# Residual seeding and split evacuation of the last output block in the raw adapter and LoRA kernel

A Trainium2 kernel in raw Bass, reviewed for correctness before it was run.

## The reference

~~~python
import numpy as np
import jax
import jax.numpy as jnp
def _softmax(x, axis=-1):
    return jax.nn.softmax(x, axis=axis)
def _gelu(x):
    return jax.nn.gelu(x, approximate=True)
def _silu(x):
    return jax.nn.silu(x)
def _sigmoid(x):
    return jax.nn.sigmoid(x)
def _layernorm(x, axis=-1, eps=1e-05):
    m = jnp.mean(x, axis=axis, keepdims=True)
    v = jnp.var(x, axis=axis, keepdims=True)
    return (x - m) / jnp.sqrt(v + eps)
def _scatter_add(tgt, idx, src, axis=0):
    return tgt.at[idx].add(src)
def _segment_sum(src, seg, n):
    return jax.ops.segment_sum(src, seg, n)
kernel_name = 'mk_adaln_ffn_d1_seqx_r8_a91e5d'
def setup_inputs(seed: int=0):
    np.random.seed(seed)
    _w = jnp.asarray
    def _rec_inputs():
        import jax
        import jax.numpy as jnp
        _rk = jax.random.key(seed)
        x = -7.109e-05 + 0.9999 * jax.random.normal(jax.random.fold_in(_rk, 1), (8, 128, 512), jnp.float32)
        _lenS = 128 - jax.random.randint(jax.random.fold_in(_rk, 7), (8,), 0, max(1, 128 // 4) + 1, jnp.int32)
        _lenS2 = 128 - jax.random.randint(jax.random.fold_in(_rk, 8), (8,), 0, max(1, 128 // 4) + 1, jnp.int32)
        itok_B_1_14 = jax.random.randint(jax.random.fold_in(_rk, 11), (8,), 1, 15, jnp.int32)
        return (x, itok_B_1_14)
    x, itok_B_1_14 = _rec_inputs()
    def _L0_cond_setup():
        import jax, jax.numpy as jnp
        import numpy as np
        B, S, D_IN = (8, 256, 512)
        A, D_OUT = (16, 512)
        key = jax.random.key(seed)
        k1, k2, k3 = jax.random.split(key, 3)
        x = jax.random.normal(k1, (B, S, D_IN), dtype=jnp.float32)
        weight = jax.random.normal(k2, (A, D_OUT, D_IN), dtype=jnp.float32) * 0.02
        adapter_ids = jax.random.randint(k3, (B,), 0, A, dtype=jnp.int64)
        return {'x': x, 'weight': weight, 'adapter_ids': adapter_ids}
    _L0_cond_all = _L0_cond_setup()
    _L0_cond_in = {k: v for k, v in _L0_cond_all.items() if k in ('weight',)}
    del _L0_cond_all
    def _L0_ffn_setup():
        import jax, jax.numpy as jnp
        import numpy as np
        IMAGE_START_POS = 34
        Q_START = IMAGE_START_POS + 72 + 1
        Q_END = -1
        LORA_ALPHA = 32
        LORA_RANK = 16
        SCALING = LORA_ALPHA / LORA_RANK
        key = jax.random.key(seed)
        ks = jax.random.split(key, 7)
        B_, S, D, O, E, R = (4, 256, 512, 512, 8, LORA_RANK)
        s = 0.02
        return {'x': jax.random.normal(ks[0], (B_, S, D), jnp.float32), 'W': jax.random.normal(ks[1], (O, D), jnp.float32) * s, 'b': jax.random.normal(ks[2], (O,), jnp.float32) * s, 'A': jax.random.normal(ks[3], (E, R, D), jnp.float32) * s, 'B': jax.random.normal(ks[4], (E, O, R), jnp.float32) * s, 'router_W': jax.random.normal(ks[5], (E, D), jnp.float32) * s, 'router_b': jax.random.normal(ks[6], (E,), jnp.float32) * s}
    _L0_ffn_all = _L0_ffn_setup()
    _L0_ffn_in = {k: v for k, v in _L0_ffn_all.items() if k in ('W', 'b', 'A', 'B', 'router_W', 'router_b')}
    del _L0_ffn_all
    return {'x': x, 'itok_B_1_14': itok_B_1_14, 'L0_cond_weight': _L0_cond_in['weight'], 'L0_ffn_W': _L0_ffn_in['W'], 'L0_ffn_b': _L0_ffn_in['b'], 'L0_ffn_A': _L0_ffn_in['A'], 'L0_ffn_B': _L0_ffn_in['B'], 'L0_ffn_router_W': _L0_ffn_in['router_W'], 'L0_ffn_router_b': _L0_ffn_in['router_b']}
def reference(x, itok_B_1_14, L0_cond_weight, L0_ffn_W, L0_ffn_b, L0_ffn_A, L0_ffn_B, L0_ffn_router_W, L0_ffn_router_b):
    import jax
    import jax.numpy as jnp
    def _L0_cond_ref(x, weight, adapter_ids):
        import jax, jax.numpy as jnp
        import numpy as np
        B, S, D_IN = (8, 256, 512)
        A, D_OUT = (16, 512)
        w = weight[adapter_ids]
        return jnp.einsum('bij,bkj->bik', x, w)
    def _L0_ffn_ref(x, W, b, A, B, router_W, router_b):
        import jax, jax.numpy as jnp
        import numpy as np
        IMAGE_START_POS = 34
        Q_START = IMAGE_START_POS + 72 + 1
        Q_END = -1
        LORA_ALPHA = 32
        LORA_RANK = 16
        SCALING = LORA_ALPHA / LORA_RANK
        x_q = x[:, Q_START:Q_END, :]
        q = x_q.mean(axis=1)
        logits = q @ router_W.T + router_b
        routing = jax.nn.softmax(logits, axis=-1)
        base = x @ W.T + b
        t = jnp.einsum('bsd,erd->bser', x, A)
        lora = jnp.einsum('bser,eor,be->bso', t, B, routing) * SCALING
        return base + lora
    x = x + _L0_ffn_ref(_L0_cond_ref(x, L0_cond_weight, itok_B_1_14), L0_ffn_W, L0_ffn_b, L0_ffn_A, L0_ffn_B, L0_ffn_router_W, L0_ffn_router_b)
    return x
_drawn_inputs = setup_inputs
def setup_inputs(seed=0):
    import zlib
    import numpy as np
    out = dict(_drawn_inputs(seed))
    spreads = {}
    factors = {'L0_ffn_b': 2.909,
     'L0_ffn_A': 4.662,
     'L0_ffn_B': 4.658,
     'L0_ffn_router_W': 8.0,
     'L0_ffn_router_b': 8.0}
    for name, (base, spread) in spreads.items():
        noise = np.random.default_rng([zlib.crc32(name.encode()), seed]).standard_normal(out[name].shape)
        drawn = base * np.exp(spread * noise) if base else spread * noise
        out[name] = jnp.asarray(drawn.astype(out[name].dtype))
    for name, factor in factors.items():
        out[name] = (out[name] * factor).astype(out[name].dtype)
    return out
~~~

## The kernel before

This version passed the check below.

~~~python
from contextlib import ExitStack
import concourse.bass as bass
from concourse import mybir
P = 128
F32 = mybir.dt.float32
F32R = mybir.dt.float32r
BF16 = mybir.dt.bfloat16
ALU = mybir.AluOpType
ACT = mybir.ActivationFunctionType
AX = mybir.AxisListType
Q_START, Q_END = 107, 127
LORA_SCALE = 2.0
CONSTS = 44
def adapter_lora_kernel(nc, xT0, xT, ids, wcT, rest0, rest1, rest2, rest3, out):
    _, _, _, C, S = xT.shape
    ALONE = xT0.shape[0]
    PAIRS = xT.shape[0] + ALONE // 2
    B = 2 * PAIRS
    D = C * P
    NADAPT = wcT.shape[0]
    E = (CONSTS - C) // (C + 1)
    R = P // E
    FIRST = CONSTS + 2 * D
    SECOND = FIRST + 2 * D
    THIRD = SECOND + 2 * D
    N2 = 2 * S
    G4 = 4
    GROUPS = B // G4
    LAST = GROUPS - 1
    RAW = 4
    WARM_UPS = 11
    A_PART = 1
    W_PART = [0, 2, 3, 4]
    T = 32
    NT = P // T
    assert S == P and C == 4 and B == 8 and RAW == G4 == ALONE
    with ExitStack() as ctx:
        def sb(name, shape, dt=F32):
            return ctx.enter_context(nc.sbuf_tensor(name, shape, dt))
        def psum(name):
            return ctx.enter_context(nc.psum_tensor(name, [P, D], F32))
        def sem(name):
            return ctx.enter_context(nc.semaphore(name))
        xT_raw = sb("xT_raw", [P, B, C, S])
        wc_raw = sb("wc_raw", [P, B, C, D])
        rest_raw = sb("rest_raw", [P, THIRD])
        xT_hi = [sb(f"xT_hi{n}", [P, C, S], F32R) for n in range(2)]
        xT_lo = [sb(f"xT_lo{n}", [P, C, S], F32R) for n in range(2)]
        wc_hi = [sb(f"wc_hi{n}", [P, C, D], F32R) for n in range(2)]
        wc_lo = [sb(f"wc_lo{n}", [P, C, D], F32R) for n in range(2)]
        az_hi = sb("az_hi", [P, C + 1, C, P], F32R)
        az_lo = sb("az_lo", [P, C + 1, C, P], F32R)
        b_hi = sb("b_hi", [P, D], F32R)
        b_lo = sb("b_lo", [P, D], F32R)
        ones = sb("ones", [P, P])
        mask = sb("mask", [P, E])
        warm = sb("warm", [P, D], BF16)
        junk = sb("junk", [P, 1])
        yT_hi = [sb(f"yT_hi{g}", [P, C, G4, S], F32R) for g in range(GROUPS)]
        yT_lo = [sb(f"yT_lo{g}", [P, C, G4, S], F32R) for g in range(GROUPS)]
        q = sb("q", [P, G4, C])
        prod = sb("prod", [P, G4, C, E])
        part = sb("part", [P, G4, E])
        logit = sb("logit", [P, G4, E])
        nmax = sb("nmax", [P, G4])
        expd = sb("expd", [P, G4, E])
        esum = sb("esum", [P, G4])
        rsum = sb("rsum", [P, G4])
        picked = sb("picked", [P, G4, E])
        rout = sb("rout", [P, G4])
        tsT_hi = sb("tsT_hi", [P, G4, S], F32R)
        tsT_lo = sb("tsT_lo", [P, G4, S], F32R)
        y_turn, yT_raw = ([wc_raw[:, RAW - 2 + n].rearrange("p c o -> p (c o)")[:, D * m:D * (m + 1)]
                           .rearrange("p (k c s) -> p k c s", k=NT, c=C) for m in range(G4)] for n in range(2))
        o_sb = wc_raw[:, 0:2].rearrange("p a c o -> p (a c o)").rearrange("p (g c b s) -> p g c b s", g=PAIRS, c=C, b=2)
        ps_y = psum("ps_y")
        ps_yT = psum("ps_yT")
        ps_t = psum("ps_t")
        ps_l = psum("ps_l")
        ps_o = [psum(f"ps_o{c}") for c in range(C)]
        rw = rest_raw[:, 0:C * E]
        rbias = rest_raw[:, C * E:C * E + E]
        bias = rest_raw[:, C * E + E:CONSTS]
        az_at = [CONSTS + D, CONSTS, FIRST, SECOND, SECOND + D]
        az_raw = [rest_raw[:, n:n + D] for n in az_at]
        b_raw = rest_raw[:, FIRST + D:SECOND]
        x_in = [sem(f"x{b}_in") for b in range(ALONE)] + [sem(f"x_pair{g}_in") for g in range(ALONE // 2, PAIRS)]
        wc_in = [[sem(f"wc{b}_in{n}") for n in range(2)] for b in range(B)]
        rest_in = [sem(f"rest{n}_in") for n in range(4)]
        stored = [sem(f"stored{c}") for c in range(C)]
        last_stored = [sem(f"last_stored{n}") for n in range(C + 2)]
        warm_ready = sem("warm_ready")
        mask_set = sem("mask_set")
        mask_ready = sem("mask_ready")
        ones_ready = sem("ones_ready")
        az_hi_ready = sem("az_hi_ready")
        az_lo_ready = sem("az_lo_ready")
        b_hi_ready = sem("b_hi_ready")
        b_lo_ready = sem("b_lo_ready")
        xT_hi_ready = sem("xT_hi_ready")
        xT_lo_ready = sem("xT_lo_ready")
        wc_hi_ready = sem("wc_hi_ready")
        wc_lo_ready = sem("wc_lo_ready")
        y_done = sem("y_done")
        y_turned = sem("y_turned")
        yT_in = [[sem(f"yT{b}_in{n}") for n in range(2)] for b in range(RAW, B)]
        yT_done = sem("yT_done")
        yT_hi_ready = sem("yT_hi_ready")
        yT_lo_ready = sem("yT_lo_ready")
        q_ready = sem("q_ready")
        prod_ready = sem("prod_ready")
        part_ready = sem("part_ready")
        logit_done = sem("logit_done")
        logit_ready = sem("logit_ready")
        nmax_ready = sem("nmax_ready")
        exp_ready = sem("exp_ready")
        rsum_ready = sem("rsum_ready")
        rout_ready = sem("rout_ready")
        t_done = sem("t_done")
        tsT_hi_ready = sem("tsT_hi_ready")
        tsT_lo_ready = sem("tsT_lo_ready")
        o_done = [sem(f"o_done{c}") for c in range(C)]
        o_ready = [sem(f"o_ready{c}") for c in range(C)]
        last_pair_done = sem("last_pair_done")
        last_half_ready = [sem(f"last_half_ready{i}") for i in range(2)]
        HALF = C // 2
        def flat(t):
            return t.rearrange("p c s -> p (c s)")
        def per_chunk(t):
            return t.rearrange("p (c s) -> p c s", c=C)
        def half_of(h):
            return slice(HALF * h, HALF * (h + 1))
        def x_arrived(b):
            return x_in[b if b < ALONE else b // 2 + ALONE // 2]
        def yT_bank(b):
            return ps_yT if b % 2 else ps_y
        def y_bank(b):
            return ps_yT if b >= RAW and b % 2 else ps_y
        def yT_home(quads, b):
            return quads[b // G4][:, :, b % G4, :]
        def pairs_of(g, c):
            first = g * G4 // 2
            return slice(first, first + (1 if g == LAST and c == C - 1 else 2))
        def halves_split(b, h):
            return 2 * (b - RAW) + h + 1
        def move_blocks(queue, b, parts=range(NT)):
            queue.wait_ge(y_turned, b - RAW + 1)
            for n in parts:
                queue.dma_start(yT_raw[b % G4][:, n].rearrange("p c s -> p (c s)"),
                                y_turn[b % G4][n * T:(n + 1) * T].rearrange("p k c s -> p k (c s)"))\
                    .then_inc(yT_in[b - RAW][n // HALF], 16)
        def store_last_half(queue, i):
            queue.wait_ge(last_half_ready[i], 1)
            queue.dma_start(out[PAIRS - 1, :, C - 1, i * S:(i + 1) * S], o_sb[:, PAIRS - 1, C - 1, i])\
                .then_inc(last_stored[C + i], 16)
        block = ctx.enter_context(nc.Block())
        @block.sync
        def _(sp):
            _, a = nc.values_load_multi_w_load_instructions(
                ids, engines=[mybir.EngineType.SP], min_val=0, max_val=NADAPT - 1,
                skip_runtime_bounds_check_because="each load of an adapter checks its own address against the table")
            def load_wc(b, h):
                sp.dma_start(wc_raw[:, b, half_of(h), :].rearrange("p c o -> p (c o)"),
                             wcT[bass.ds(a[b], 1), h].rearrange("a p c o -> (a p) (c o)"))\
                    .then_inc(wc_in[b][h], 16)
            def load_x(b):
                sp.dma_start(flat(xT_raw[:, b]), xT0[b]).then_inc(x_arrived(b), 16)
            def load_x_pair(g):
                sp.dma_start(xT_raw[:, 2 * g:2 * g + 2].rearrange("p b c s -> p (b c s)"),
                             xT[g - ALONE // 2].rearrange("p b c s -> p (b c s)")).then_inc(x_arrived(2 * g), 16)
            def load_rest(n, rest, cols):
                sp.dma_start(rest_raw[:, cols], rest).then_inc(rest_in[n], 16)
            load_wc(0, 0)
            load_wc(0, 1)
            load_x(1)
            load_wc(1, 0)
            load_wc(1, 1)
            load_x(2)
            load_wc(2, 0)
            load_wc(2, 1)
            load_x(3)
            load_wc(3, 0)
            load_wc(3, 1)
            load_rest(0, rest0, slice(CONSTS + D, FIRST))
            load_rest(1, rest1, slice(0, CONSTS + D))
            load_rest(2, rest2, slice(FIRST, SECOND))
            for g in range(ALONE // 2, PAIRS):
                load_x_pair(g)
                for b in (2 * g, 2 * g + 1):
                    load_wc(b, 0)
                    load_wc(b, 1)
                    if b == RAW:
                        load_rest(3, rest3, slice(SECOND, THIRD))
            def store(g, c, landed):
                pairs = pairs_of(g, c)
                sp.wait_ge(o_ready[c], g + 1)
                sp.dma_start(out[pairs, :, c].rearrange("g p m -> p g m"),
                             o_sb[:, pairs, c].rearrange("p g b s -> p g (b s)")).then_inc(landed, 16)
            for b in range(RAW, B):
                move_blocks(sp, b, range(HALF))
            for c in range(C):
                store(0, c, stored[c])
            for c in range(C):
                store(LAST, c, last_stored[c])
            store_last_half(sp, 0)
            for c in range(C):
                sp.wait_ge(stored[c], 16)
            for n in range(C + 2):
                sp.wait_ge(last_stored[n], 16)
        @block.gpsimd
        def _(pool):
            nc.gpsimd.memset(mask[:], LORA_SCALE).then_inc(mask_set, 1)
            nc.gpsimd.memset(ones[:], 1.0).then_inc(ones_ready, 1)
            pool.wait_ge(mask_set, 1)
            nc.gpsimd.affine_select(out=mask[:], in_=mask[:], compare_op=ALU.is_ge, fill=0.0, base=0,
                                    pattern=[[-R, E]], channel_multiplier=1).then_inc(mask_set, 1)
            pool.wait_ge(mask_set, 2)
            nc.gpsimd.affine_select(out=mask[:], in_=mask[:], compare_op=ALU.is_ge, fill=0.0, base=R - 1,
                                    pattern=[[R, E]], channel_multiplier=-1).then_inc(mask_ready, 1)
            for b in range(RAW, B):
                move_blocks(pool, b, range(HALF, NT))
        @block.scalar
        def _(act):
            copy = nc.scalar.copy
            def hi_az(n):
                act.wait_ge(rest_in[(0, 1, 2, 3, 3)[n]], 16)
                copy(flat(az_hi[:, n]), az_raw[n]).then_inc(az_hi_ready, 1)
            def hi_b():
                act.wait_ge(rest_in[2], 16)
                copy(b_hi[:], b_raw).then_inc(b_hi_ready, 1)
            def hi_yT(b):
                if b < RAW:
                    act.wait_ge(yT_done, b + 1)
                    copy(yT_home(yT_hi, b), per_chunk(yT_bank(b)[:])).then_inc(yT_hi_ready, 1)
                else:
                    for n in range(2):
                        act.wait_ge(yT_in[b - RAW][n], 16 * HALF)
                    copy(yT_home(yT_hi, b).rearrange("p c (n s) -> p c n s", n=NT),
                         yT_raw[b % G4].rearrange("p n c s -> p c n s")).then_inc(yT_hi_ready, 1)
            def hi_x(b):
                act.wait_ge(x_arrived(b), 16)
                copy(flat(xT_hi[b % 2]), flat(xT_raw[:, b])).then_inc(xT_hi_ready, 1)
            def hi_wc(b):
                for h in range(2):
                    act.wait_ge(wc_in[b][h], 16)
                    copy(flat(wc_hi[b % 2][:, half_of(h), :]), flat(wc_raw[:, b, half_of(h), :]))\
                        .then_inc(wc_hi_ready, 1)
            def exponent(g):
                act.wait_ge(nmax_ready, g + 1)
                for i in range(G4):
                    nc.scalar.activation(expd[:, i, :], logit[:, i, :], ACT.Exp, bias=nmax[:, i:i + 1], scale=1.0,
                                         accum_out=esum[:, i:i + 1]).then_inc(exp_ready, 1)
            def hi_tsT(g):
                act.wait_ge(rout_ready, G4 * (g + 1))
                act.wait_ge(t_done, g + 1)
                for i in range(G4):
                    nc.scalar.activation(tsT_hi[:, i, :], ps_t[:, i * S:(i + 1) * S], ACT.Copy,
                                         scale=rout[:, i:i + 1]).then_inc(tsT_hi_ready, 1)
            act.wait_ge(mask_ready, 1)
            act.dma_start(flat(xT_raw[:, 0]), xT0[0]).then_inc(x_arrived(0), 16)
            act.wait_ge(warm_ready, 1)
            nc.scalar.activation(junk[:], warm[:, 0:1], ACT.Exp)
            hi_yT(0)
            hi_yT(1)
            hi_yT(2)
            hi_az(0)
            hi_az(1)
            hi_yT(3)
            hi_az(2)
            hi_b()
            hi_x(4)
            hi_wc(4)
            exponent(0)
            hi_x(5)
            hi_wc(5)
            hi_az(3)
            hi_az(4)
            act.wait_ge(y_done, 5 - RAW)
            hi_x(6)
            hi_wc(6)
            act.wait_ge(y_done, 6 - RAW)
            hi_x(7)
            hi_wc(7)
            hi_tsT(0)
            hi_yT(4)
            hi_yT(5)
            hi_yT(6)
            hi_yT(7)
            exponent(LAST)
            hi_tsT(LAST)
            store_last_half(act, 1)
        @block.vector
        def _(dve):
            tt = nc.vector.tensor_tensor
            stt = nc.vector.scalar_tensor_tensor
            def lo_az(n):
                dve.wait_ge(az_hi_ready, n + 1)
                tt(flat(az_lo[:, n]), az_raw[n], flat(az_hi[:, n]).bitcast(F32), ALU.subtract)\
                    .then_inc(az_lo_ready, 1)
            def lo_b():
                dve.wait_ge(b_hi_ready, 1)
                tt(b_lo[:], b_raw, b_hi[:].bitcast(F32), ALU.subtract).then_inc(b_lo_ready, 1)
            def lo_x(b):
                dve.wait_ge(xT_hi_ready, b - RAW + 1)
                tt(flat(xT_lo[b % 2]), flat(xT_raw[:, b]), flat(xT_hi[b % 2]).bitcast(F32), ALU.subtract)\
                    .then_inc(xT_lo_ready, 1)
            def lo_wc(b, halves=range(2)):
                for h in halves:
                    part_h = half_of(h)
                    dve.wait_ge(wc_hi_ready, halves_split(b, h))
                    tt(flat(wc_lo[b % 2][:, part_h, :]), flat(wc_raw[:, b, part_h, :]),
                       flat(wc_hi[b % 2][:, part_h, :]).bitcast(F32), ALU.subtract).then_inc(wc_lo_ready, 1)
            def lo_yT(b):
                hi, lo = yT_home(yT_hi, b), yT_home(yT_lo, b)
                sums = q[:, b % G4, :]
                dve.wait_ge(yT_hi_ready, b + 1)
                if b < RAW:
                    tt(lo, per_chunk(yT_bank(b)[:]), hi.bitcast(F32), ALU.subtract).then_inc(yT_lo_ready, 1)
                    nc.vector.tensor_reduce(sums, per_chunk(yT_bank(b)[:])[:, :, Q_START:Q_END], AX.X, ALU.add)\
                        .then_inc(q_ready, 1)
                else:
                    tt(lo.rearrange("p c (n s) -> p c n s", n=NT), yT_raw[b % G4].rearrange("p n c s -> p c n s"),
                       hi.rearrange("p c (n s) -> p c n s", n=NT).bitcast(F32), ALU.subtract).then_inc(yT_lo_ready, 1)
                    nc.vector.tensor_reduce(sums, yT_raw[b % G4][:, NT - 1, :, Q_START - S + T:Q_END - S + T], AX.X,
                                            ALU.add).then_inc(q_ready, 1)
            def turn(b):
                dve.wait_ge(y_done, b - RAW + 1)
                nc.vector.transpose(y_turn[b % G4].rearrange("p k c s -> p c k s"), y_bank(b)[:].rearrange(
                    "p (c s k) -> p c k s", c=C, k=NT)).then_inc(y_turned, 1)
            def router_parts(g):
                dve.wait_ge(q_ready, G4 * (g + 1))
                tt(prod.rearrange("p b c e -> p (b c) e"),
                   q.rearrange("p b c -> p (b c)").unsqueeze(2).to_broadcast([P, G4 * C, E]),
                   rw.unsqueeze(1).to_broadcast([P, G4, C * E]).rearrange("p b (c e) -> p b c e", c=C), ALU.mult)\
                    .then_inc(prod_ready, 1)
                dve.wait_ge(prod_ready, g + 1)
                nc.vector.tensor_reduce(part[:], prod.rearrange("p b c e -> p b e c"), AX.X, ALU.add)\
                    .then_inc(part_ready, 1)
            def logits(g):
                dve.wait_ge(logit_done, g + 1)
                stt(out=logit[:], in0=ps_l[:, 0:G4 * E].rearrange("p (b e) -> p b e", b=G4),
                    scalar=1.0 / (Q_END - Q_START), in1=rbias.unsqueeze(1).to_broadcast([P, G4, E]), op0=ALU.mult,
                    op1=ALU.add).then_inc(logit_ready, 1)
                dve.wait_ge(logit_ready, g + 1)
                nc.vector.tensor_reduce(nmax[:], logit[:], AX.X, ALU.max, negate=True).then_inc(nmax_ready, 1)
            def routing(g):
                dve.wait_ge(exp_ready, G4 * (g + 1))
                nc.vector.reciprocal(rsum[:], esum[:]).then_inc(rsum_ready, 1)
                dve.wait_ge(rsum_ready, g + 1)
                for i in range(G4):
                    stt(out=picked[:, i, :], in0=expd[:, i, :], scalar=rsum[:, i:i + 1], in1=mask[:], op0=ALU.mult,
                        op1=ALU.mult, accum_out=rout[:, i:i + 1]).then_inc(rout_ready, 1)
            def lo_tsT(g):
                dve.wait_ge(tsT_hi_ready, G4 * (g + 1))
                for i in range(G4):
                    stt(out=tsT_lo[:, i, :], in0=ps_t[:, i * S:(i + 1) * S], scalar=rout[:, i:i + 1],
                        in1=tsT_hi[:, i, :].bitcast(F32), op0=ALU.mult, op1=ALU.subtract).then_inc(tsT_lo_ready, 1)
            def finish(g, c):
                pairs = pairs_of(g, c)
                n = pairs.stop - pairs.start
                dve.wait_ge(o_done[c], g + 1)
                stt(out=o_sb[:, pairs, c], in0=ps_o[c][:, 0:n * N2].rearrange("p (g b s) -> p g b s", g=n, b=2),
                    scalar=bias[:, c:c + 1],
                    in1=xT_raw[:, 2 * pairs.start:2 * pairs.stop, c, :].rearrange("p (g b) s -> p g b s", b=2),
                    op0=ALU.add, op1=ALU.add).then_inc(o_ready[c], 1)
            nc.vector.memset(warm[:], 0.0).then_inc(warm_ready, 1)
            lo_yT(0)
            lo_yT(1)
            lo_yT(2)
            lo_az(0)
            lo_az(1)
            lo_yT(3)
            dve.wait_ge(rest_in[1], 16)
            router_parts(0)
            lo_az(2)
            lo_x(4)
            lo_b()
            logits(0)
            lo_wc(4)
            lo_x(5)
            lo_wc(5)
            lo_az(3)
            turn(4)
            dve.wait_ge(mask_ready, 1)
            routing(0)
            lo_x(6)
            lo_wc(6)
            turn(5)
            lo_x(7)
            lo_wc(7)
            turn(6)
            lo_az(4)
            lo_tsT(0)
            turn(7)
            for b in range(RAW, B):
                lo_yT(b)
            for b in range(G4):
                dve.wait_ge(x_arrived(b), 16)
            finish(0, 0)
            finish(0, 1)
            router_parts(LAST)
            finish(0, 2)
            finish(0, 3)
            logits(LAST)
            routing(LAST)
            lo_tsT(LAST)
            for c in range(C):
                finish(LAST, c)
            dve.wait_ge(last_pair_done, 1)
            for i in range(2):
                stt(out=o_sb[:, PAIRS - 1, C - 1, i], in0=ps_y[:, i * S:(i + 1) * S], scalar=bias[:, C - 1:C],
                    in1=xT_raw[:, B - 2 + i, C - 1, :], op0=ALU.add, op1=ALU.add).then_inc(last_half_ready[i], 1)
        @block.tensor
        def _(pe):
            mm = nc.tensor.matmul
            def y_across(b, c):
                if c == 0:
                    pe.wait_ge(x_arrived(b), 16)
                    if b >= 2:
                        pe.wait_ge(q_ready, b - 1)
                if c % HALF == 0:
                    pe.wait_ge(wc_in[b][c // HALF], 16)
                for o in range(C):
                    last = mm(yT_bank(b)[:, o * S:(o + 1) * S], wc_raw[:, b, c, o * P:(o + 1) * P], xT_raw[:, b, c, :],
                              start=(c == 0 and o == 0), stop=(c == C - 1 and o == C - 1))
                if c == C - 1:
                    last.then_inc(yT_done, 1)
            def y_split(b, c):
                i = b % 2
                if c == 0:
                    if b == RAW:
                        pe.wait_ge(q_ready, b - 1)
                    pe.wait_ge(xT_lo_ready, b - RAW + 1)
                if c % HALF == 0:
                    pe.wait_ge(wc_lo_ready, halves_split(b, c // HALF))
                bank = y_bank(b)
                mm(bank[:], xT_hi[i][:, c, :], wc_hi[i][:, c, :], start=(c == 0), stop=False)
                mm(bank[:], xT_hi[i][:, c, :], wc_lo[i][:, c, :], start=False, stop=False)
                last = mm(bank[:], xT_lo[i][:, c, :], wc_hi[i][:, c, :], start=False, stop=(c == C - 1))
                if c == C - 1:
                    last.then_inc(y_done, 1)
            def products(n, bank, yT, start, stop):
                for c in range(C):
                    for k, (stat, mov) in enumerate(((az_hi, 0), (az_lo, 0), (az_hi, 1))):
                        last = mm(bank, stat[:, n, c, :], yT[mov][:, c].rearrange("p b s -> p (b s)"),
                                  start=(start and c == 0 and k == 0), stop=(stop and c == C - 1 and k == 2))
                return last
            def yT_of(g, batches=slice(0, G4)):
                return yT_hi[g][:, :, batches], yT_lo[g][:, :, batches]
            def half(i):
                return slice(2 * i, 2 * i + 2)
            def half_cols(i):
                return slice(N2 * i, N2 * (i + 1))
            def project(g):
                pe.wait_ge(az_lo_ready, A_PART + 1)
                pe.wait_ge(yT_hi_ready, G4 * (g + 1))
                for c in range(C):
                    for stat in (az_hi, az_lo):
                        mm(ps_t[:], stat[:, A_PART, c, :], yT_hi[g][:, c].rearrange("p b s -> p (b s)"),
                           start=(c == 0 and stat is az_hi), stop=False)
                pe.wait_ge(yT_lo_ready, G4 * (g + 1))
                for c in range(C):
                    last = mm(ps_t[:], az_hi[:, A_PART, c, :], yT_lo[g][:, c].rearrange("p b s -> p (b s)"),
                              start=False, stop=(c == C - 1))
                last.then_inc(t_done, 1)
            def base_half(i, c):
                products(W_PART[c], ps_o[c][:, half_cols(i)], yT_of(0, half(i)), i == 0, False)
            def base(g, c):
                if g > 0:
                    pe.wait_ge(o_ready[c], g)
                products(W_PART[c], ps_o[c][:], yT_of(g), True, False)
            def lora_into(bank, batches, c):
                cols = slice(c * P, (c + 1) * P)
                for k, (stat, mov) in enumerate(((b_hi, tsT_hi), (b_lo, tsT_hi), (b_hi, tsT_lo))):
                    last = mm(bank, stat[:, cols], mov[:, batches].rearrange("p b s -> p (b s)"), start=False,
                              stop=(k == 2))
                return last
            def lora(g, c):
                pe.wait_ge(tsT_lo_ready, G4 * (g + 1))
                lora_into(ps_o[c][:], slice(0, G4), c).then_inc(o_done[c], 1)
            def logits(g):
                pe.wait_ge(part_ready, g + 1)
                mm(ps_l[:, 0:G4 * E], ones[:], part.rearrange("p b e -> p (b e)"), start=True, stop=True)\
                    .then_inc(logit_done, 1)
            pe.wait_ge(warm_ready, 1)
            for _ in range(WARM_UPS):
                mm(ps_l[:], warm[:, 0:P], warm[:], start=True, stop=True)
            for b in range(RAW):
                for c in range(C):
                    y_across(b, c)
            pe.wait_ge(az_lo_ready, 1)
            pe.wait_ge(yT_lo_ready, 2)
            base_half(0, 0)
            project(0)
            pe.wait_ge(ones_ready, 1)
            logits(0)
            base_half(1, 0)
            pe.wait_ge(az_lo_ready, 3)
            base(0, 1)
            for c in range(C):
                y_split(4, c)
            for c in range(C):
                y_split(5, c)
            pe.wait_ge(az_lo_ready, 4)
            base(0, 2)
            pe.wait_ge(y_turned, 1)
            for c in range(C):
                y_split(6, c)
            pe.wait_ge(y_turned, 2)
            for c in range(C):
                y_split(7, c)
            pe.wait_ge(az_lo_ready, 5)
            base(0, 3)
            pe.wait_ge(b_lo_ready, 1)
            for c in range(C):
                lora(0, c)
            project(LAST)
            logits(LAST)
            for c in range(C - 1):
                base(LAST, c)
            for c in range(C - 1):
                lora(LAST, c)
            pe.wait_ge(o_ready[C - 1], LAST)
            products(W_PART[C - 1], ps_o[C - 1][:, 0:N2], yT_of(LAST, half(0)), True, False)
            lora_into(ps_o[C - 1][:, 0:N2], half(0), C - 1).then_inc(o_done[C - 1], 1)
            pe.wait_ge(y_turned, 3)
            products(W_PART[C - 1], ps_y[:, 0:N2], yT_of(LAST, half(1)), True, False)
            lora_into(ps_y[:, 0:N2], half(1), C - 1).then_inc(last_pair_done, 1)
def kernel(x, itok_B_1_14, L0_cond_weight, L0_ffn_W, L0_ffn_b, L0_ffn_A, L0_ffn_B, L0_ffn_router_W,
           L0_ffn_router_b):
    import numpy as np
    import concourse.bacc as bacc
    from concourse.bass_utils import run_bass_kernel_spmd
    x, wc, w, bias, a, b, rw, rb = (np.asarray(v) for v in (
        x, L0_cond_weight, L0_ffn_W, L0_ffn_b, L0_ffn_A, L0_ffn_B, L0_ffn_router_W, L0_ffn_router_b))
    nb, s, d = x.shape
    c = d // P
    e, r, _ = a.shape
    def contraction_first(m):
        m = np.moveaxis(m.reshape(*m.shape[:-1], c, P), (-1, -2), (-3, -2))
        return np.ascontiguousarray(m)
    az = np.concatenate([a.reshape(e * r, d), w]).reshape(c + 1, P, d)
    consts = np.concatenate([contraction_first(rw).reshape(P, c * e), np.broadcast_to(rb.reshape(1, e), (P, e)),
                             bias.reshape(c, P).T], axis=1)
    xT = contraction_first(x).reshape(nb, P, c, s)
    azT = contraction_first(az).reshape(c + 1, P, d)
    bT = b.transpose(0, 2, 1).reshape(e * r, d)
    wcT = contraction_first(wc).reshape(-1, P, 2, c // 2, d).transpose(0, 2, 1, 3, 4)
    arrays = {
        "xT0": xT[:4].reshape(4, P, c * s),
        "xT": np.ascontiguousarray(xT[4:].reshape(-1, 2, P, c, s).transpose(0, 2, 1, 3, 4)),
        "ids": np.ascontiguousarray(np.asarray(itok_B_1_14).reshape(1, nb)),
        "wcT": np.ascontiguousarray(wcT),
        "rest0": azT[1],
        "rest1": np.concatenate([consts, azT[0]], axis=1),
        "rest2": np.concatenate([azT[2], bT], axis=1),
        "rest3": np.concatenate([azT[3], azT[4]], axis=1),
    }
    nc = bacc.Bacc("TRN2", target_bir_lowering=False, num_devices=1)
    args = [nc.dram_tensor(f"in_{n}_dram", v.shape, mybir.dt.from_np(v.dtype), kind="ExternalInput").ap()
            for n, v in arrays.items()]
    out = nc.dram_tensor("out_0_dram", (nb // 2, P, c, 2 * s), F32, kind="ExternalOutput").ap()
    adapter_lora_kernel(nc, *args, out)
    got = run_bass_kernel_spmd(nc, [{f"in_{n}_dram": v for n, v in arrays.items()}], core_ids=[0])
    outT = got.results[0]["out_0_dram"].reshape(nb // 2, P, c, 2, s)
    return np.ascontiguousarray(outT.transpose(0, 3, 4, 2, 1).reshape(nb, s, d))
~~~

## The change

The change shortens the kernel's tail. The last half-block of output (chunk `C - 1` of the last pair) gets its residual and bias before its matmuls rather than after them. A zero matmul opens the accumulation in `ps_y`, VectorE writes `x + bias` there, and the products and the LoRA matmuls accumulate on top. Only plain copies remain at the end, one half on VectorE and the other on ScalarE, so that the two stores leave at about the same time.

~~~diff
--- before.py
+++ after.py
@@ -120,8 +120,10 @@
         tsT_hi_ready = sem("tsT_hi_ready")
         tsT_lo_ready = sem("tsT_lo_ready")
         o_done = [sem(f"o_done{c}") for c in range(C)]
         o_ready = [sem(f"o_ready{c}") for c in range(C)]
+        last_pair_begun = sem("last_pair_begun")
+        residual_added = sem("residual_added")
         last_pair_done = sem("last_pair_done")
         last_half_ready = [sem(f"last_half_ready{i}") for i in range(2)]
         HALF = C // 2
         def flat(t):
@@ -287,8 +289,10 @@
             hi_yT(6)
             hi_yT(7)
             exponent(LAST)
             hi_tsT(LAST)
+            act.wait_ge(last_pair_done, 1)
+            copy(o_sb[:, PAIRS - 1, C - 1, 1], ps_y[:, S:2 * S]).then_inc(last_half_ready[1], 1)
             store_last_half(act, 1)
         @block.vector
         def _(dve):
             tt = nc.vector.tensor_tensor
@@ -403,14 +407,16 @@
             finish(0, 3)
             logits(LAST)
             routing(LAST)
             lo_tsT(LAST)
-            for c in range(C):
+            for c in range(C - 1):
                 finish(LAST, c)
+            dve.wait_ge(last_pair_begun, 1)
+            nc.vector.tensor_scalar(ps_y[:, 0:N2].rearrange("p (b s) -> p b s", b=2), xT_raw[:, B - 2:B, C - 1, :],
+                                    bias[:, C - 1:C], None, op0=ALU.add).then_inc(residual_added, 1)
+            finish(LAST, C - 1)
             dve.wait_ge(last_pair_done, 1)
-            for i in range(2):
-                stt(out=o_sb[:, PAIRS - 1, C - 1, i], in0=ps_y[:, i * S:(i + 1) * S], scalar=bias[:, C - 1:C],
-                    in1=xT_raw[:, B - 2 + i, C - 1, :], op0=ALU.add, op1=ALU.add).then_inc(last_half_ready[i], 1)
+            nc.vector.tensor_copy(o_sb[:, PAIRS - 1, C - 1, 0], ps_y[:, 0:S]).then_inc(last_half_ready[0], 1)
         @block.tensor
         def _(pe):
             mm = nc.tensor.matmul
             def y_across(b, c):
@@ -519,13 +525,15 @@
             for c in range(C - 1):
                 base(LAST, c)
             for c in range(C - 1):
                 lora(LAST, c)
+            pe.wait_ge(y_turned, 3)
+            mm(ps_y[:, 0:N2], warm[:, 0:P], warm[:, 0:N2], start=True, stop=False).then_inc(last_pair_begun, 1)
             pe.wait_ge(o_ready[C - 1], LAST)
             products(W_PART[C - 1], ps_o[C - 1][:, 0:N2], yT_of(LAST, half(0)), True, False)
             lora_into(ps_o[C - 1][:, 0:N2], half(0), C - 1).then_inc(o_done[C - 1], 1)
-            pe.wait_ge(y_turned, 3)
-            products(W_PART[C - 1], ps_y[:, 0:N2], yT_of(LAST, half(1)), True, False)
+            pe.wait_ge(residual_added, 1)
+            products(W_PART[C - 1], ps_y[:, 0:N2], yT_of(LAST, half(1)), False, False)
             lora_into(ps_y[:, 0:N2], half(1), C - 1).then_inc(last_pair_done, 1)
 def kernel(x, itok_B_1_14, L0_cond_weight, L0_ffn_W, L0_ffn_b, L0_ffn_A, L0_ffn_B, L0_ffn_router_W,
            L0_ffn_router_b):
     import numpy as np
~~~

## The check

The check is the build for the chip, then a run in the instruction-level simulator with its race detector on. The run must end, and the outputs must be finite and agree with the reference within bounds. The ways it can end:

A. it passes
B. a data race: two accesses to the same memory (SBUF, PSUM or DRAM) that nothing orders, a PSUM bank conflict among them
C. a semaphore race: a wait that different increments can meet, or an increment or clear that is not ordered with a wait and can change what the wait sees
D. deadlock or hang: instructions wait on each other for ever, whether the build finds the cycle, the simulator stops, or the run times out
E. NaN or inf turns up in an output or on the way
F. wrong values: finite, but they differ from the reference by more than the check allows
G. a read of memory that was never written or still holds another tile's data, or an access out of bounds
H. the build refuses the kernel: no space, an operand or instruction that the hardware rules do not allow, or a check of the builder such as low-precision accumulation
I. the chip stops the program with an error

## The review, before the run

**Reuse of `ps_y`.** Its earlier users are batches 0, 2, 4 and 6. The last reader is `turn(6)`, the third increment of `y_turned`. `pe.wait_ge(y_turned, 3)` now stands before the zero matmul, so the bank is free. Safe.

**Seeding.** The matmul of `warm` uses `start=True` over 128 output partitions and columns 0:256. It clears the bank's written-bits and sets them for exactly the columns used later. VectorE writes leave the bits alone (the Trainium skill, "PSUM — Partial Sum Buffer"). The later `products(..., False, False)` therefore adds onto the fp32 seed. `warm` is zero and `warm_ready` was awaited. A small doubt remains over a VectorE write into a group opened with `stop=False`.

**Order around the seed.** PE increments `last_pair_begun`, VectorE waits for 1, writes, and increments `residual_added`; PE waits for 1 before the products. Meanwhile PE writes `ps_o[C - 1]`, another bank. Safe.

**Deadlock.** VectorE's `finish(LAST, 0..2)` needs `o_done[c]` at 2, and PE raises these before the zero matmul. PE's wait `o_ready[C - 1] >= 1` is met by `finish(0, 3)`. `finish(LAST, C - 1)` needs only the `ps_o[C - 1]` products, which do not depend on `residual_added`. There is no cycle.

**Semaphores.** `last_pair_done` gets one increment and two waits for 1. `last_half_ready[0]` comes from VectorE and is awaited by SP. `last_half_ready[1]` comes from ScalarE and is awaited by ScalarE before its DMA. The count rises from 84 to 86. Safe.

**SBUF.** `o_sb` aliases `wc_raw[:, 0:2]`, whose last readers are PE's first two batches. `last_pair_done` is later in PE's order, so ScalarE's new write follows them. The two copies write disjoint columns. `xT_raw[:, 6:8]` and `bias` had already reached VectorE through earlier waits.

**Shapes and dtypes.** The `tensor_scalar` input and output are both `[P, 2, S]`, with an fp32 output into PSUM and one `[P, 1]` scalar. Both copies are `[P, S]`. Safe.

**Numerics.** Only the order of the fp32 additions changes.

**Evacuation: the least trusted place.** ScalarE runs `act.wait_ge(last_pair_done, 1)` and then `copy(o_sb[:, PAIRS - 1, C - 1, 1], ps_y[:, S:2 * S])`. VectorE runs `dve.wait_ge(last_pair_done, 1)` and then `nc.vector.tensor_copy(o_sb[:, PAIRS - 1, C - 1, 0], ps_y[:, 0:S])`. One PE increment releases both, and nothing orders one after the other.

`ps_y` is `[P, 512]` fp32, exactly one 2 KiB bank. Columns 0:128 and 128:256 are bytes 0–511 and 512–1023 of that bank, on all four quadrants. The Trainium skill, "PSUM — Partial Sum Buffer", says that two engines in one bank and quadrant collide even when both read and the columns are disjoint, and that colliding readers mostly get wrong data.

By the cycle table in the Trainium skill, "VectorE: DVE Perf Modes", the copies take about (120+128)/0.96 ≈ 258 ns and (172+128)/1.2 = 250 ns. Starting from one signal, they would overlap almost entirely.

The previous code never does this. VectorE's `lo_yT(b)` waits for ScalarE's `yT_hi_ready`. `lo_tsT` waits for all four of `hi_tsT`'s reads with `tsT_hi_ready, G4 * (g + 1)`. Both old last-half additions ran on VectorE. So the earlier pass gives no evidence that the check tolerates two engines reading one bank unordered. A second bank for half 1, or one copy waiting on the other, would avoid the conflict. The remaining uncertainty is whether the detector counts a read against a read.

Chances: A 0.32, B 0.57, C 0.01, D 0.01, E 0.01, F 0.03, G 0.01, H 0.03, I 0.01.

Forecast: B

## The result

The version failed with a data race.

~~~text
PsumBankConflict: PSUM bank conflict (core 0): Activation READ(ps_y) and the earlier DVE READ(ps_y) both use PSUM bank 0, partitions 0-31, and nothing orders them: the earlier instruction is DVE instruction #75 and engine Activation is only synchronized with DVE instructions through #73. Two engines may not access one 2048-byte PSUM bank within the same 32-partition quadrant at the same time, reads included and whether or not their bytes overlap (here partitions 0-127 on DVE and 0-127 on Activation): the bank is one single-ported RAM per partition and the hardware does not arbitrate. On trn2 the NEFF runs to completion and NRT reports TRAINIUM_NC_ERROR_TYPE_PSUM_COLLISION (NRT_EXEC_COMPLETED_WITH_ERR, code 1004), a colliding read can return corrupted data and a colliding Activation or DVE write is mostly dropped; measured for every pairing of a PE write, an Activation read or write and a DVE read or write in one block, clean across quadrants and across banks. Order the two with a semaphore wait, or put them on different banks. (neuron-cc's scheduler fences such pairs, in a pass concourse does not run; Tile serializes the accesses to each PSUM bank.)
Prior Instruction I-446 : DVE TensorCopy wait:S[last_pair_done]>=1 out=[dt.float32@wc_raw_set+3840:[[16384, 128], [1, 128]]] in=[dt.float32@ps_y_set:[[512, 128], [1, 128]]]  update:S[last_half_ready0]++1
Current Instruction I-307 : ACT TensorCopy wait:S[last_pair_done]>=1 out=[dt.float32@wc_raw_set+3968:[[16384, 128], [1, 128]]] in=[dt.float32@ps_y_set+128:[[512, 128], [1, 128]]]  update:S[last_half_ready1]++1
~~~

## Why

**The fault.** Two copies added by the change read the same PSUM bank from two engines, and nothing orders them:

- On ScalarE: `copy(o_sb[:, PAIRS - 1, C - 1, 1], ps_y[:, S:2 * S]).then_inc(last_half_ready[1], 1)`.
- On VectorE: `nc.vector.tensor_copy(o_sb[:, PAIRS - 1, C - 1, 0], ps_y[:, 0:S]).then_inc(last_half_ready[0], 1)`.

`ps_y` is allocated as `[P, D]` fp32 with `D` = 512, which is 2048 bytes per partition and so one whole bank. With `S` = 128, the copies read bytes 0–511 and 512–1023 of it on all 128 partitions. The bytes are disjoint, but bank and quadrants are shared, and that is the unit the message names: "reads included and whether or not their bytes overlap".

**Why nothing orders them.** Each engine waits for `last_pair_done` to reach 1. The last LoRA matmul on `ps_y` raises it once. That orders both copies after PE, but neither after the other.

**The numbers in the message.** Counting VectorE's data instructions in code order, without separate waits, gives 72 through `finish(LAST, 2)`. The new `tensor_scalar` is then 73, `finish(LAST, C - 1)` is 74 and `tensor_copy` is 75.

ScalarE knows of VectorE through 73 by way of PE. PE waited on `residual_added`, which instruction 73 raises, before the products, and it raised `last_pair_done` afterwards. Instruction 75 lies beyond that point, as the message says. The printed instructions confirm the pair: both show `wait:S[last_pair_done]>=1`, and their inputs are `ps_y_set` and `ps_y_set+128`.

**What the change removed.** Before, both last-half additions ran on VectorE, so they were not accesses by two engines. Where ScalarE and VectorE share a PSUM bank elsewhere, a semaphore orders them: `lo_yT` waits for `yT_hi_ready` and `lo_tsT` waits for `tsT_hi_ready`.

**Lines that have nothing to do with it.** The zero matmul, the `tensor_scalar` seed, `residual_added`, `last_pair_begun` and the moved `y_turned` wait all come earlier. No conflict was reported on them before the run stopped.

**Smallest repair (not run).** Put `act.wait_ge(last_half_ready[0], 1)` before ScalarE's copy. VectorE's copy raises that semaphore on its own completion and does not depend on this ScalarE copy, so no cycle arises. SP's wait for the same value still holds, because nothing lowers it. This cures the collision rather than silencing the check, since the second read cannot start until the first has finished.

The cost is that the copies no longer overlap, which gives up the speed the split was meant to bring. Leaving both copies on VectorE would also avoid the conflict, which is between two engines (not run). Copies that truly overlap would have to use different banks or different quadrants, for instance half 1 in another bank, with its own opening matmul, seed and products (not run).

**Not settled.** The run stopped at this conflict. It does not show whether the seeded accumulation gives the right values, nor whether the repaired tail would be faster than the version before.

## On a chip

It would probably do harm on a chip: the PSUM page that the review cites reports that simultaneous ScalarE and VectorE reads of one bank and quadrant raised a collision error on every execute measured, and that colliding reads mostly returned wrong data. The tool message gives the same error and says that a colliding read can return corrupted data. This kernel itself was not run on a chip, but both copies are released by one increment, so they would probably overlap.

## The review in hindsight

The review was right and named the exact pair. The deciding step was to ask what orders the two copies against each other, rather than only against PE: "One PE increment releases both, and nothing orders one after the other." It then sized `ps_y` as one bank and applied the rule per bank and quadrant, so the disjoint columns did not count as safety.

The comparison with the earlier code also held. Every older sharing of a bank between ScalarE and VectorE there has a semaphore, so the earlier pass said nothing about an unordered pair.

It kept 0.32 for a pass because it could not tell whether the detector counts a read against a read. The tool message settles that: it does. The cycle estimates for the copies made overlap plausible but were not needed, because the check asks for an ordering and not for a measured overlap.

## What to carry to other kernels

When work on one PSUM tile is split between ScalarE and VectorE, look for what orders the two engines' accesses against each other. A common wait on the matmul that produced the data orders each after PE and leaves the pair unordered. Judge sharing by bank and 32-partition quadrant: disjoint columns do not separate two accesses, and two reads conflict as well.
